# A change to a kernel

A Trainium2 kernel in raw Bass. Each change is traced through the code before it is run; then its result is given, and at the end why.

## The inputs

From the reference program:

~~~python
kernel_name = 'mk_perceiver_d2_seqx_r8_18cf1c'
~~~

The reference program's inputs, by name, type and shape:

~~~text
x: float32 [1, 64, 256]
ctx_512: float32 [1, 6272, 64]
L0_xattn_Wq: float32 [256, 256]
L0_xattn_Wkv_expand: float32 [512, 64]
L0_xattn_Wout: float32 [256, 256]
L0_attn_gamma: float32 [256]
L0_attn_beta: float32 [256]
L0_attn_W_in: float32 [1024, 256]
L0_attn_W_out: float32 [256, 512]
L0_attn_dt: float32 [512]
L0_ffn_Wg: float32 [8, 256, 256]
L0_ffn_Wu: float32 [8, 256, 256]
L0_ffn_Wd: float32 [8, 256, 256]
L0_ffn_Ga: float32 [2, 256, 64]
L0_ffn_Gb: float32 [2, 64, 256]
L0_ffn_Ua: float32 [2, 256, 64]
L0_ffn_Ub: float32 [2, 64, 256]
L0_ffn_Da: float32 [2, 256, 64]
L0_ffn_Db: float32 [2, 64, 256]
L0_ffn_Wr: float32 [256, 8]
L0_ffn_temperature: float32 [1]
L1_xattn_Wq: float32 [2048, 256]
L1_xattn_w_kc_q: float32 [16, 128, 192]
L1_xattn_w_kc_kv: float32 [16, 128, 64]
L1_xattn_W_qr: float32 [16, 192, 64]
L1_xattn_W_kr: float32 [16, 64, 64]
L1_xattn_Wo: float32 [256, 2048]
L1_attn_W_attn: float32 [256, 768]
L1_attn_b_attn: float32 [768]
L1_attn_W_proj: float32 [256, 256]
L1_attn_b_proj: float32 [256]
L1_ffn_router_w: float32 [32, 256]
L1_ffn_w_gate: float32 [32, 256, 96]
L1_ffn_w_up: float32 [32, 256, 96]
L1_ffn_w_down: float32 [32, 96, 256]
~~~

## The kernel

This version passes the check below. Parts that the changes do not touch are left out, as marked.

~~~python
from contextlib import ExitStack
import math
import numpy as np
import concourse.bass as bass
from concourse import mybir
F32 = mybir.dt.float32
F32R = mybir.dt.float32r
BF16 = mybir.dt.bfloat16
ALU = mybir.AluOpType
ACT = mybir.ActivationFunctionType
AX = mybir.AxisListType.X
P = 128
S = 64
D = 256
DC = D // P
EPS = 1e-5
FMAX = float(np.finfo(np.float32).max)
HUGE = 1e30
A_HD, A_NH = 16, 16
B_INNER = 512
C_E, C_F, C_R, C_LORA = 8, 256, 64, 2
GOLDEN_CENTER = 1.0 / math.e
GOLDEN_LOWER = 0.5 - math.log(4.0 / 3.0)
GOLDEN_UPPER = 0.5
CTX, L = 6272, 64
NT = CTX // P
X_H, X_K, X_CQ, X_R = 16, 128, 192, 64
X_HALF = X_CQ // 2
E_HD, E_NH = 8, 32
F_E, F_K, F_I = 32, 8, 96
GRP = 2
GH = X_H // GRP
GQ = GH * S
QT = GQ // P
BODY = 7
NPASS = NT // BODY
KGROUPS = -(-NT // 4)
KEYS_FIRST = 4
KEYS_HALF = 8
KEYS_LAST = 11
CHUNK = BODY * P
HALF = CHUNK // 2
HALVES = ((0, 4), (4, BODY))
F_STEPS = F_E // 4
BANK = 512
C_ID, C_ADDA, C_CAPA, C_ADDE, C_CAPE, C_PAR, C_BLKA, C_BLKE, C_ROPE, C_ONE, C_NH = (
    0, 128, 192, 256, 320, 384, 386, 394, 410, 666, 667)
C_N = 672
# ... lines 49 to 70 left out
def rope(length, dim, each=2):
    inv = (1.0 / np.float32(10000.0) ** (np.arange(0, dim, 2, dtype=np.float32) / np.float32(dim)))
    f = np.arange(length, dtype=np.float32)[:, None] * inv.astype(np.float32)[None, :]
    return (np.repeat(np.sin(f), each, axis=-1).astype(np.float32),
            np.repeat(np.cos(f), each, axis=-1).astype(np.float32))
SLOT = (0, 1, 2, 0, 1, 2, 1)
SLOT_AGE = (4, 2, 4, 3, 3, 3, 2)
SPLIT = (0, 1, 2, 3, 0, 1, 2)
SPLIT_AGE = (3, 3, 3, 7, 4, 4, 4)
C_PAIR = (1, 2, 3, 0)
QK_BANK = (5, 3, 4, 5)
QHK_BANK = (6, 7)
QBIG_BANK = ((2, 3), (3, 0))
Q_BANK = (2, 3)
FOLDS_FIRST = 4
FOLD_BANK = (1, 2)
MAX_BANK = (6, 7, 4, 5)
LOW_POOL = (3, 4)
LAG = 2
MAX_AFTER = (1, 1, 1, 1, 1, 1, 2)
NORMS = ("a", "b", "b2", "c", "d", "e", "f")
def low_parts(g, i, j):
    if g == 0 and j in LOW_POOL:
        return "probs_low_pool", i * len(LOW_POOL) + (LOW_POOL.index(j) + 1)
    each = BODY - len(LOW_POOL)
    if g == 0:
        return "probs_low", i * each + (1 + sum(k not in LOW_POOL for k in range(j)))
    return "probs_low", i * BODY + (each * NPASS + j + 1)
W = dict(start=11, xT=4, d_xT=8, a_softmax=3, a_probs=3, a_o=2, a_oT=2, b_norm=10, b_gate=4, c_norm=13,
         max=7, q_rope=4, d_norm=10, max_row=4, den=5, e_norm=13, e_softmax=14, e_probs=1, e_o=2, e_oT=2, f_norm=11)
LOADS = dict(x=1, cst=1, actx=2, awkv=1, awq=1, awo=1, b=3, bw=2, cgu_first=1, lora=3, cgu=1, cdown=1, ctx=1,
             rope=1, wr=2, wo=2, wq=1, kcq=1, fwr=1, ebias=2, ew=2, fgu=1, fdown=1)
def build(nc, dram, out):
    with ExitStack() as ctx:
        base = -(-nc.sbuf_base // 64) * 64
        width = (nc.sbuf_usable_end - base) // 4 - 16
        ctx.enter_context(nc.sbuf_tensor("arena", [P, width], F32))
        def at(name, col, shape, dtype=F32):
            assert col + math.prod(shape[1:]) <= width, name
            return nc.alloc_sbuf_tensor_at(name, shape, dtype, offset=base + 4 * col)
# ... lines 111 to 118 left out
        R9 = 45952
        R10 = 49024
        VEC = R10 + C_N + 3 * D + 2 * P
        WORK = VEC + 512
# ... lines 123 to 154 left out
        probs = at("probs", R7, [P, 3, GQ])
        st_hl = at("st_hl", R7 + 1536, [P, CHUNK], F32R)
        st_h1 = at("st_h1", R7 + 2432, [P, CHUNK], F32R)
        q_hh = at("q_hh", R7 + 3328, [P, X_H * S], F32R)
        q_lm = at("q_lm", R7 + 4352, [P, X_H * S], F32R)
        probs_h = at("probs_h", R7 + 5376, [P, 4, GQ], F32R)
        probs_l = at("probs_l", R7 + 7424, [P, 4, GQ], F32R)
        x_wqr = at("x_wqr", R8, [P, X_H // 2, X_CQ])
        x_wkr = at("x_wkr", R8 + 1536, [P, X_H // 2, L])
        lora_in = at("lora_in", R8 + 2048, [P, DC, C_LORA, 2, C_R])
        lora_mid = at("lora_mid", R8 + 2560, [P, DC, C_LORA, C_R])
        lora_out = at("lora_out", R8 + 2816, [P, 3, D])
        c_mid = at("c_mid", R8, [P, 4, C_F])
        c_midT = at("c_midT", R8 + 1024, [P, 4, 2, P])
        b_win = at("b_win", R9, [P, DC, 2 * B_INNER])
        b_wout = at("b_wout", R9 + 2048, [P, B_INNER // P, D])
        ctx_un = at("ctx_un", R9, [L + 1, GRP, GQ])
        ctx_n = at("ctx_n", R9 + 1024, [L, GRP, GQ])
        den_diag = at("den_diag", R9 + 2048, [P, QT, P])
        key_max = at("key_max", R9 + 2560, [P, QT, 2 * NPASS])
        q_max = at("q_max", R9 + 2616, [P, QT])
        q_max_split = at("q_max_split", R9 + 2632, [P, QT, 2], F32R)
        den_inv = at("den_inv", R9 + 2624, [P, QT])
        f_wr = at("f_wr", R9 + 2640, [P, DC, F_E])
        e_bv = at("e_bv", R9 + 2704, [P, D])
        cst = at("cst", R10, [P, C_N])
        res = at("res", R10 + C_N, [S, D])
        nrm = at("nrm", R10 + C_N + D, [S, D])
# ... lines 183 to 187 left out
        b_z = at("b_z", WORK + 1024, [P, 4, S])
        st_kvh = at("st_kvh", WORK, [P, BODY, L + 1], F32R)
        st_kv = at("st_kv", WORK + 1024, [P, BODY, L])
        st_kvl = at("st_kvl", WORK + 512, [P, BODY, L + 1], F32R)
# ... lines 192 to 197 left out
        ident = cst[:, C_ID:C_ID + P]
        rope_q = cst[0:X_HALF, C_ROPE:C_ROPE + 4 * S].rearrange("p (n s) -> p n s", n=4)
        used = [0]
        def cols(w, rows=P):
            used[0] += w
            assert used[0] <= 512
            return vec[0:rows, used[0] - w:used[0]]
# ... lines 205 to 219 left out
        ps = ctx.enter_context(nc.psum_tensor("ps", [P, 8 * BANK], F32))
        def bank(b, n=BANK, start=0, rows=slice(0, P)):
            return ps[rows, b * BANK + start:b * BANK + start + n]
        sems = {}
        def ev(name):
            if name not in sems:
                sems[name] = ctx.enter_context(nc.semaphore(name))
            return sems[name]
        def loaded(eng, name):
            eng.wait_ge(ev("ld_" + name), 16 * LOADS[name])
        steps = {"dve": 0}
        def mark(ins):
            steps["dve"] += 1
            ins.then_inc(ev("dve_step"), 1)
            return steps["dve"]
        def link(eng, ins):
            eng.wait_ge(ev("dve_step"), mark(ins))
# ... lines 237 to 243 left out
        def _(sp):
            def load(name, dst, src):
                sp.dma_start(dst, src).then_inc(ev("ld_" + name), 16)
# ... lines 247 to 275 left out
            load("ebias", e_bp[:, :], dram["e_bp"].partition_broadcast(S))
            sp.wait_ge(ev("q_low"), GRP)
            sp.wait_ge(ev("wo_fold_psum"), X_H // 2)
            load("ew", e_w[:, :, :], dram["e_w"])
# ... lines 280 to 286 left out
        def _(pool):
            def norm_scale(t):
                pool.wait_ge(ev("variance"), 1 + NORMS.index(t))
                pool.tensor_tensor(rstd, var_eps, cst[0:S, C_NH:C_NH + 1], ALU.pow).then_inc(ev("rstd"), 1)
            loaded(pool, "cst")
            norm_scale("a")
# ... lines 293 to 299 left out
            pool.tensor_tensor(kv[:, :, :].rearrange("p t (f e) -> p t f e", e=2), pairs,
                               cos.unsqueeze(3).broadcast_to([P, NT, half, 2]), ALU.mult).then_inc(ev("rope_cos"), 1)
            for a, b in ((0, half), (half, 0)):
                pool.tensor_tensor(
# ... lines 304 to 332 left out
            def pool_low(i, j):
                pool.wait_ge(ev("probs"), i * BODY + (j + 1))
                pool.tensor_tensor(probs_l[:, SPLIT[j], :], probs[:, SLOT[j], :], probs_h[:, SPLIT[j], :].bitcast(F32),
                                   ALU.subtract).then_inc(ev("probs_low_pool"), 1)
# ... lines 337 to 353 left out
        def _(act):
            def softmax_exp(t):
                sc, nh = att[t]["sc"], att[t]["nh"]
                for u in range(2):
                    hs = slice(u * nh // 2, (u + 1) * nh // 2)
                    act.wait_ge(ev(t + "_shifted"), u + 1)
                    act.activation(sc[:, hs, :], sc[:, hs, :], ACT.Exp).then_inc(ev(t + "_exp"), 1)
            def probs_turned(t):
                pairs = att[t]["nh"] // 2
                for u in range(2):
                    act.wait_ge(ev(t + "_probsT_psum"), u + 1)
                    act.activation(att[t]["pt"][:, u * pairs // 2:(u + 1) * pairs // 2, :],
                                   bank(6 + u, pairs // 2 * P).rearrange("p (j q) -> p j q", j=pairs // 2),
                                   ACT.Copy).then_inc(ev(t + "_probsT"), 1)
            act.wait_ge(ev("dt_min"), 1)
            act.activation(dt_e, dt_col, ACT.Exp, bias=dt_min, scale=-1.0).then_inc(ev("dt_exp"), 1)
            act.activation(dt_row[:, :], dt_row[:, :], ACT.Exp, bias=dt_min, scale=-1.0,
                           accum_out=dt_sum).then_inc(ev("dt_exp"), 1)
# ... lines 372 to 374 left out
            for n in range(4):
# ... lines 376 to 379 left out
                act.activation(x_qk[:, n // 2, 8 * (n % 2):8 * (n % 2) + 8, :],
                               bank(QK_BANK[n], rows=slice(0, X_HALF)).rearrange("p (h d) -> p h d", h=8),
                               ACT.Copy).then_inc(ev("qk_fold"), 1)
            act.wait_ge(ev("c_logits"), 1)
            act.wait_ge(ev("temp_inv"), 1)
            act.activation(inh, bank(1, C_E), ACT.Sigmoid, scale=temp_inv).then_inc(ev("c_inh"), 1)
            act.preload_act_table(ACT.Exp)
            act.wait_ge(ev("c_dist"), 1)
            act.activation(w_zone, dist, ACT.Exp, scale=-1.0 / 0.1).then_inc(ev("c_exp"), 1)
            act.activation(fallback[:, 0:C_E], dist, ACT.Exp, scale=-1.0 / 0.3).then_inc(ev("c_exp"), 1)
            act.preload_act_table(ACT.Silu)
            act.wait_ge(ev("qk_fold_psum"), 4)
            for j in range(C_E // 2):
                if j == C_E // 2 - 1:
                    act.wait_ge(ev("lora_x_psum"), 1)
                    act.activation(lora_x[:, :, :], bank(6, 2 * S).rearrange("p (q s) -> p q s", q=2),
                                   ACT.Copy).then_inc(ev("lora_x"), 1)
                act.wait_ge(ev("c_gu"), j + 1)
                act.activation(c_mid[:, j, :], bank(2 + j, C_F), ACT.Silu).then_inc(ev("c_silu"), 1)
            act.preload_act_table(ACT.Exp)
            def keys_high(n):
                w = min(4, NT - 4 * n) * P
                act.wait_ge(ev("keysT"), n + 1)
                act.activation(keys[0:L, n * BANK:n * BANK + w], bank(n % 2, w, rows=slice(0, L)),
                               ACT.Copy).then_inc(ev("keys_high"), 1)
            for n in range(2):
                act.wait_ge(ev("c_midT_psum"), n + 1)
                act.activation(c_midT[:, 2 * n:2 * n + 2, :, :],
                               bank(2 + n).rearrange("p (j f q) -> p j f q", j=2, f=2),
                               ACT.Copy).then_inc(ev("c_midT"), 1)
            act.wait_ge(ev("lora_m_psum"), 1)
            act.activation(lora_m[:, :], bank(7, S), ACT.Copy).then_inc(ev("lora_m"), 1)
            for n in range(KEYS_HALF):
                keys_high(n)
            for n in range(2):
                act.wait_ge(ev("qhk_psum"), n + 1)
                act.activation(qhk[:, 8 * n:8 * n + 8, :], bank(QHK_BANK[n]).rearrange("p (h s) -> p h s", h=8),
                               ACT.Copy).then_inc(ev("qhk"), 1)
                if n == 0:
                    for k in range(KEYS_HALF, KEYS_LAST):
                        keys_high(k)
            def queries_high(g):
                q, at_q = bank(Q_BANK[g], GQ, rows=slice(0, L)), slice(g * GQ, (g + 1) * GQ)
                act.wait_ge(ev("q_psum"), g + 1)
                act.activation(q_hh[0:L, at_q], q, ACT.Copy).then_inc(ev("q_high"), 1)
                act.activation(q_hh[L:2 * L, at_q], q, ACT.Copy).then_inc(ev("q_high"), 1)
            queries_high(0)
            for n in range(KEYS_LAST, KGROUPS):
                keys_high(n)
            for n in range(X_H // 2):
                if n == FOLDS_FIRST:
                    queries_high(1)
                act.wait_ge(ev("wo_fold_psum"), n + 1)
                act.activation(x_wo[0:L, 2 * n:2 * n + 2, :],
                               bank(FOLD_BANK[n % 2], rows=slice(0, L)).rearrange("p (h d) -> p h d", h=2),
                               ACT.Copy).then_inc(ev("wo_fold"), 1)
            for g in range(GRP):
                def exps(i):
                    for j in range(BODY):
                        t = i * BODY + (g * NT + j)
                        scores = bank(1 + SLOT[j], GQ)
                        act.wait_ge(ev("scores"), t + 1)
                        if not (isinstance(t, int) and t < SPLIT_AGE[j]):
                            act.wait_ge(ev("weighted"), t + (1 - SPLIT_AGE[j]))
                        act.activation(probs_h[:, SPLIT[j], :], scores, ACT.Exp).then_inc(ev("probs_high"), 1)
                        if not (isinstance(t, int) and t < SLOT_AGE[j]):
                            last = j - SLOT_AGE[j]
                            if last >= 0:
                                name, n = low_parts(g, i, last)
                            elif isinstance(i, int) and i == 0:
                                name, n = low_parts(g - 1, NPASS - 1, last + BODY)
                            else:
                                name, n = low_parts(g, i - 1, last + BODY)
                            act.wait_ge(ev(name), n)
                        act.activation(probs[:, SLOT[j], :], scores, ACT.Exp).then_inc(ev("probs"), 1)
                exps(0)
                with act.Fori(1, NPASS) as i:
                    exps(i)
                act.wait_ge(ev("weighted"), (g + 1) * NT)
                act.activation(ctx_un[:, g, :], bank(4 * g, GQ, rows=slice(0, L + 1)),
                               ACT.Copy).then_inc(ev("ctx_un"), 1)
            softmax_exp("e")
            probs_turned("e")
            act.wait_ge(ev("f_shift"), 1)
            act.activation(f_exp, bank(1, F_E), ACT.Exp, bias=f_shift).then_inc(ev("f_exp"), 1)
            act.preload_act_table(ACT.Silu)
            for u in range(F_STEPS):
# ... lines 467 to 473 left out
        def _(dve):
            def norm(t, src, dst):
                link(dve, dve.bn_stats(stats, src))
                link(dve, dve.bn_aggr(mean_var, stats))
                dve.tensor_scalar(var_eps, mean_var[:, 1:2], EPS, None, ALU.add).then_inc(ev("variance"), 1)
                dve.wait_ge(ev("rstd"), 1 + NORMS.index(t))
                dve.tensor_scalar(dst, src, mean_var[:, 0:1], rstd, ALU.subtract,
                                  ALU.mult).then_inc(ev("norm"), 1)
            def turned_twice(t, b=0):
                dve.wait_ge(ev(t + "_xT_psum"), 1)
                src = bank(b, 2 * S).rearrange("p (c s) -> p c s", c=DC).unsqueeze(2)
                dve.tensor_copy(xT[:, :, :, :], src.broadcast_to([P, DC, 2, S])).then_inc(ev(t + "_xT"), 1)
            def head_blocks(t):
                a = att[t]
# ... lines 488 to 507 left out
            def queries(t):
                dve.wait_ge(ev(t + "_q_psum"), 1)
                if t == "e":
                    for c in range(DC):
                        dve.tensor_scalar(qT[:, c, :], bank(3, S, c * S), e_bias[:, c:c + 1], att[t]["scale"],
                                          ALU.add, ALU.mult).then_inc(ev(t + "_q"), 1)
                else:
                    dve.tensor_scalar(qT, bank(3, DC * S).rearrange("p (c s) -> p c s", c=DC), att[t]["scale"], None,
                                      ALU.mult).then_inc(ev(t + "_q"), 1)
# ... lines 517 to 520 left out
                def each(v, hs):
                    return v[:, hs].unsqueeze(2).broadcast_to([P, half, S])
# ... lines 523 to 543 left out
            def add_halves(done, count, b, last):
                dve.wait_ge(ev(done), count)
                link(dve, dve.tensor_tensor(res[:, :], bank(b, D, rows=slice(0, S)), res[:, :], ALU.add))
                ins = dve.tensor_tensor(res[:, :], bank(b, D, rows=slice(S, 2 * S)), res[:, :], ALU.add)
                if last:
                    ins.then_inc(ev("result"), 1)
                else:
                    link(dve, ins)
# ... lines 552 to 559 left out
            dve.tensor_reduce(dt_min, dt_row[:, :], AX, ALU.min).then_inc(ev("dt_min"), 1)
            dve.reciprocal(temp_inv, temp).then_inc(ev("temp_inv"), 1)
            softmax("a")
            dve.wait_ge(ev("dt_exp"), 2)
# ... lines 564 to 576 left out
            dve.wait_ge(ev("b_proj"), 1)
            dve.tensor_scalar(b_clip[:, :, :], proj, -15.0, 15.0, ALU.max, ALU.min).then_inc(ev("b_clipped"), 1)
            link(dve, dve.tensor_tensor(b_z[:, :, :], proj[:, 0:4, :],
                                        dt_w.unsqueeze(2).broadcast_to([P, 4, S]), ALU.mult))
# ... lines 581 to 593 left out
            link(dve, dve.tensor_scalar(dist, inh, GOLDEN_CENTER, None, ALU.subtract))
            dve.scalar_tensor_tensor(dist, dist, -1.0, dist, ALU.mult, ALU.max).then_inc(ev("c_dist"), 1)
            dve.wait_ge(ev("c_zone"), 1)
            link(dve, dve.scalar_tensor_tensor(zone, inh, GOLDEN_UPPER, zone, ALU.is_le, ALU.mult))
# ... lines 598 to 618 left out
            for j in range(C_E // 2):
                dve.wait_ge(ev("c_silu"), j + 1)
                dve.scalar_tensor_tensor(c_mid[:, j, :], c_mid[:, j, :], w_c[:, C_PAIR[j]:C_PAIR[j] + 1], bank(2 + j, C_F, C_F),
                                         ALU.mult, ALU.mult).then_inc(ev("c_mid"), 1)
            def keys_low(n):
                w = min(4, NT - 4 * n) * P
                dve.wait_ge(ev("keys_high"), n + 1)
                dve.tensor_tensor(keys[L:2 * L, n * BANK:n * BANK + w], bank(n % 2, w, rows=slice(0, L)),
                                  keys[0:L, n * BANK:n * BANK + w].bitcast(F32),
                                  ALU.subtract).then_inc(ev("keys_low"), 1)
            for n in range(2):
                keys_low(n)
            add_halves("c_sum", 1, 4, False)
            def rotate(n):
                hs = slice(8 * n, 8 * n + 8)
                def tab(k):
                    return rope_q[:, k, :].unsqueeze(1).broadcast_to([X_HALF, 8, S])
                lo, hi = (bank(b, rows=slice(0, X_HALF)).rearrange("p (h s) -> p h s", h=8) for b in QBIG_BANK[n])
                dve.wait_ge(ev("qbig_psum"), n + 1)
                dve.tensor_tensor(q_lo[:, hs, :], lo, tab(0), ALU.mult).then_inc(ev("q_rot"), 1)
                dve.tensor_tensor(q_hi[:, hs, :], hi, tab(1), ALU.mult).then_inc(ev("q_rot"), 1)
                dve.tensor_tensor(q_hi_sin[:, hs, :], hi, tab(2), ALU.mult).then_inc(ev("q_rot"), 1)
                dve.tensor_tensor(q_lo_sin[:, hs, :], lo, tab(3), ALU.mult).then_inc(ev("q_rot"), 1)
                dve.wait_ge(ev("q_rot"), 4 * (n + 1))
                dve.tensor_tensor(q_lo[:, hs, :], q_lo[:, hs, :], q_hi_sin[:, hs, :],
                                  ALU.subtract).then_inc(ev("q_roped"), 1)
                dve.tensor_tensor(q_hi[:, hs, :], q_hi[:, hs, :], q_lo_sin[:, hs, :],
                                  ALU.add).then_inc(ev("q_roped"), 1)
            norm("d", res[:, :], nrm[:, :])
            for n in range(2, KEYS_FIRST):
                keys_low(n)
            turned_twice("d", 5)
            for n in range(KEYS_FIRST, KEYS_HALF + 1):
                keys_low(n)
            dve.memset(st_h1[L:L + 2, :].bitcast(F32), 1.0).then_inc(ev("st_ones"), 1)
            rotate(0)
            for n in range(KEYS_HALF + 1, KGROUPS):
                keys_low(n)
            def queries_low(g):
                at_q = slice(g * GQ, (g + 1) * GQ)
                dve.wait_ge(ev("q_high"), 2 * (g + 1))
                dve.tensor_tensor(q_lm[0:L, at_q], bank(Q_BANK[g], GQ, rows=slice(0, L)),
                                  q_hh[0:L, at_q].bitcast(F32), ALU.subtract).then_inc(ev("q_low"), 1)
            def stage(g, i, half):
                a, b = HALVES[half]
                src = bass.ds(i * CHUNK + a * P, (b - a) * P) if not isinstance(i, int) else \
                    slice(i * CHUNK + a * P, i * CHUNK + b * P)
                free = i * BODY + (g * NT - (BODY - b))
                if not isinstance(free, int) or free > 0:
                    dve.wait_ge(ev("scores"), free)
                dve.tensor_copy(st_hl[:, a * P:b * P], keys[:, src].bitcast(F32)).then_inc(ev("staged"), 1)
                dve.tensor_copy(st_h1[0:L, a * P:b * P], keys[0:L, src].bitcast(F32)).then_inc(ev("staged"), 1)
            def maximum(g, i, m):
                n = i * 2 * QT + (g * 2 * QT * NPASS + m)
                j, k = m // 2, m % 2
                dst = key_max[:, j, bass.ds(i * 2 + k, 1)] if not isinstance(i, int) else \
                    key_max[:, j, 2 * i + k:2 * i + k + 1]
                dve.wait_ge(ev("max_scores"), n + 1)
                dve.tensor_reduce(dst, bank(MAX_BANK[m % 4], HALF), AX, ALU.max).then_inc(ev("key_max"), 1)
            def low(g, i, j):
                if g == 0 and j in LOW_POOL:
                    return
                t = i * BODY + (g * NT + j)
                dve.wait_ge(ev("probs"), t + 1)
                dve.tensor_tensor(probs_l[:, SPLIT[j], :], probs[:, SLOT[j], :],
                                  probs_h[:, SPLIT[j], :].bitcast(F32), ALU.subtract).then_inc(ev("probs_low"), 1)
            def shift(g):
                dve.wait_ge(ev("key_max"), (g + 1) * 2 * QT * NPASS)
                link(dve, dve.tensor_reduce(q_max[:, :], key_max[:, :, :], AX, ALU.max))
                link(dve, dve.tensor_copy(q_max_split[:, :, 0], q_max[:, :]))
                dve.tensor_tensor(q_max_split[:, :, 1], q_max[:, :], q_max_split[:, :, 0].bitcast(F32),
                                  ALU.subtract).then_inc(ev("q_max"), 1)
                dve.wait_ge(ev("q_max_row"), g + 1)
                dve.tensor_scalar(q_lm[L:L + 2, g * GQ:(g + 1) * GQ], bank(5, GQ, rows=slice(L, L + 2)), -1.0,
                                  None, ALU.mult).then_inc(ev("q_shift"), 1)
            def invert_sums(g):
                dve.wait_ge(ev("den_psum"), g + 1)
                if g:
                    dve.wait_ge(ev("den_row"), g)
                link(dve, dve.reciprocal(den_inv[:, 0:QT], bank(5, QT)))
                dve.tensor_tensor(den_diag[:, :, :], ident.unsqueeze(1).broadcast_to([P, QT, P]),
                                  den_inv[:, 0:QT].unsqueeze(2).broadcast_to([P, QT, P]),
                                  ALU.mult).then_inc(ev("den_diag"), 1)
            def weigh(g):
                dve.wait_ge(ev("den_row"), g + 1)
                dve.tensor_tensor(ctx_n[:, g, :], bank(6, GQ, rows=slice(0, L)), ctx_un[0:L, g, :],
                                  ALU.mult).then_inc(ev("ctx_n"), 1)
            for m in range(2):
                maximum(0, 0, m)
            queries_low(0)
            for m in range(2, 4):
                maximum(0, 0, m)
            rotate(1)
            for m in range(4, 4 * QT):
                maximum(0, m // (2 * QT), m % (2 * QT))
            queries_low(1)
            with dve.Fori(2, NPASS) as i:
                for m in range(2 * QT):
                    maximum(0, i, m)
            stage(0, 0, 0)
            shift(0)
            for g in range(GRP):
                def turn(i):
                    m = 0
                    for j in range(BODY):
                        if j == 1:
                            stage(g, i, 1)
                        if j == 5 and not (isinstance(i, int) and i == NPASS - 1):
                            stage(g, i + 1, 0)
                        low(g, i, j)
                        if g + 1 < GRP:
                            for _ in range(MAX_AFTER[j]):
                                maximum(g + 1, i, m)
                                m += 1
                        if g and isinstance(i, int) and i == 0:
                            if j == 3:
                                invert_sums(g - 1)
                            if j == 4:
                                weigh(g - 1)
                turn(0)
                with dve.Fori(1, NPASS - 1) as i:
                    turn(i)
                turn(NPASS - 1)
                if g + 1 < GRP:
                    stage(g + 1, 0, 0)
                    shift(g + 1)
            invert_sums(GRP - 1)
            weigh(GRP - 1)
            add_halves("d_sum", GRP, 7, False)
            norm("e", res[:, :], nrm[:, :])
            loaded(dve, "ebias")
            link(dve, dve.tensor_tensor(res[:, :], res[:, :], e_bp[:, :], ALU.add))
            turned_twice("e")
            queries("e")
# ... lines 753 to 783 left out
        def _(pe):
            def keep_warm(n, b):
                for _ in range(n):
                    pe.matmul(bank(b), warm_data[:, :], warm_data[:, :].unsqueeze(1).broadcast_to([P, BANK // P, P]),
                              start=True, stop=True)
            def turn_x(t, src, norm, b=0, warm=(0, 7)):
                pe.wait_ge(ev("norm"), 1 + NORMS.index(norm))
                for c in range(DC):
                    ins = pe.transpose(bank(b, S, c * S), src[:, c * P:(c + 1) * P], ident[0:S, 0:S])
                ins.then_inc(ev(t + "_xT_psum"), 1)
                keep_warm(*warm)
            def mask_scores(t):
                add = cst[:, att[t]["add"]:att[t]["add"] + S].unsqueeze(1).broadcast_to([P, BANK // S, S])
                for k in range(att[t]["nh"] * S // BANK):
                    pe.matmul(bank(4 + k), ident, add, start=True, stop=False)
            def small_attention(t):
                a = att[t]
                nh, hd, pt = a["nh"], a["hd"], a["pt"]
                pairs = nh // 2
                pe.wait_ge(ev(t + "_q"), DC if t == "e" else 1)
                for c in range(DC):
                    pe.wait_ge(ev(t + "_kbd"), c + 1)
# ... lines 806 to 829 left out
                pe.wait_ge(ev(t + "_o"), 1)
                pe.transpose(bank(1, P), oT[:, :], ident).then_inc(ev(t + "_oT_psum"), 1)
                keep_warm(W[t + "_oT"], 3)
                pe.wait_ge(ev(t + "_oT"), 1)
# ... lines 834 to 839 left out
            def fold_keys(n):
                half, hh = n // 2, n % 2
                r = slice(hh * S, hh * S + S)
                loaded(pe, "wr")
                for h in range(8):
                    ins = pe.matmul(bank(QK_BANK[n], L, h * L, rows=slice(0, X_HALF)),
                                    x_wqr[r, h, half * X_HALF:(half + 1) * X_HALF], x_wkr[r, h, :],
                                    start=True, stop=True)
                ins.then_inc(ev("qk_fold_psum"), 1)
# ... lines 849 to 856 left out
            pe.matmul(bank(2, D), a_ctx[:, :, :].rearrange("p e s -> p (e s)"), a_wkv[:, D:2 * D],
                      start=True, stop=True).then_inc(ev("a_v_psum"), 1)
            loaded(pe, "cst")
            turn_x("a", nrm, "a")
# ... lines 861 to 921 left out
            def turn_keys(n):
                if n >= 2:
                    pe.wait_ge(ev("keys_low"), n - 1)
                for t in range(4 * n, min(4 * n + 4, NT)):
                    ins = pe.transpose(bank(n % 2, P, (t % 4) * P, rows=slice(0, L)), kv[:, t, :], ident)
                ins.then_inc(ev("keysT"), 1)
# ... lines 928 to 964 left out
            def first_queries(g, keys):
                for h in range(GH):
                    for d in range(DC):
                        col = (g * GH + h) * X_K
                        ins = pe.matmul(bank(QHK_BANK[g], S, h * S), x_wq[:, d, col:col + X_K], xT[:, d, 0, :],
                                        start=(d == 0), stop=(d == DC - 1))
                    if h == GH - 1:
                        ins.then_inc(ev("qhk_psum"), 1)
                    if h % 2 and keys + h // 2 < (KEYS_LAST if g else KEYS_HALF):
                        turn_keys(keys + h // 2)
            def wide_queries(g):
                pe.wait_ge(ev("qhk"), g + 1)
                for h in range(GH):
                    for half in range(2):
                        ins = pe.matmul(bank(QBIG_BANK[g][half], S, h * S, rows=slice(0, X_HALF)),
                                        x_kcq[:, g * GH + h, half * X_HALF:(half + 1) * X_HALF],
                                        qhk[:, g * GH + h, :], start=True, stop=True)
                ins.then_inc(ev("qbig_psum"), 1)
            def last_queries(g):
                pe.wait_ge(ev("q_roped"), 2 * (g + 1))
                for h in range(g * GH, (g + 1) * GH):
                    for half, q in ((0, q_lo), (1, q_hi)):
                        ins = pe.matmul(bank(Q_BANK[g], S, (h % GH) * S, rows=slice(0, L)), x_qk[:, half, h, :],
                                        q[:, h, :], start=(half == 0), stop=(half == 1))
                ins.then_inc(ev("q_psum"), 1)
            first_queries(0, KEYS_FIRST)
            turn_keys(KEYS_HALF)
# ... lines 992 to 997 left out
            pe.wait_ge(ev("qhk"), 2)
            def max_scores(g, i, m):
                n = i * 2 * QT + (g * 2 * QT * NPASS + m)
                j, k = m // 2, m % 2
                if not isinstance(n, int) or n >= 4:
                    pe.wait_ge(ev("key_max"), n - 3)
                src = bass.ds(i * CHUNK + k * HALF, HALF) if not isinstance(i, int) else \
                    slice(i * CHUNK + k * HALF, i * CHUNK + (k + 1) * HALF)
                pe.matmul(bank(MAX_BANK[m % 4], HALF), q_hh[:, g * GQ + j * P:g * GQ + (j + 1) * P], keys[:, src],
                          start=True, stop=True).then_inc(ev("max_scores"), 1)
            def max_row(g):
                pe.wait_ge(ev("q_max"), g + 1)
                for j in range(QT):
                    ins = pe.matmul(bank(5, P, j * P, rows=slice(L, L + 2)), q_max_split[:, j, :].bitcast(F32), ident,
                                    start=True, stop=True)
                ins.then_inc(ev("q_max_row"), 1)
            def sums(g):
                pe.wait_ge(ev("ctx_un"), g + 1)
                for n in range(QT):
                    ins = pe.matmul(bank(5, 1, n), ctx_un[L:L + 1, g, n * P:(n + 1) * P],
                                    cst[L:L + 1, C_ONE:C_ONE + 1], start=True, stop=True)
                ins.then_inc(ev("den_psum"), 1)
            def sums_row(g):
                pe.wait_ge(ev("den_diag"), g + 1)
                pe.matmul(bank(6, GQ, rows=slice(0, L)), cst[:, C_ONE:C_ONE + 1].broadcast_to([P, L]),
                          den_diag[:, :, :].rearrange("p j q -> p (j q)"), start=True,
                          stop=True).then_inc(ev("den_row"), 1)
            def output(g):
                pe.wait_ge(ev("ctx_n"), g + 1)
                for h in range(GH):
                    r = slice((h % 2) * S, (h % 2) * S + S)
                    ins = pe.matmul(bank(7, D, rows=r), ctx_n[:, g, h * S:(h + 1) * S], x_wo[0:L, g * GH + h, :],
                                    start=(g == 0 and h < 2), stop=(g == GRP - 1 and h >= GH - 2))
                ins.then_inc(ev("d_sum"), 1)
            def fold_output(n):
                if n >= 2:
                    pe.wait_ge(ev("wo_fold"), n - 1)
                for h in range(2):
                    ins = pe.matmul(bank(FOLD_BANK[n % 2], D, h * D, rows=slice(0, L)), x_kckv[:, 2 * n + h, :],
                                    x_wo[:, 2 * n + h, :], start=True, stop=True)
                ins.then_inc(ev("wo_fold_psum"), 1)
            pe.wait_ge(ev("q_high"), 2)
            for m in range(2):
                max_scores(0, 0, m)
            pe.wait_ge(ev("keys_low"), KGROUPS)
            wide_queries(1)
            for m in range(2, 4):
                max_scores(0, 0, m)
            loaded(pe, "wo")
            pe.wait_ge(ev("q_low"), 1)
            for k in range(FOLDS_FIRST):
                fold_output(k)
                max_scores(0, 0, 4 + k)
            last_queries(1)
            for m in range(4):
                max_scores(0, 1, m)
            for k in range(FOLDS_FIRST, X_H // 2):
                fold_output(k)
                max_scores(0, 1, k)
            with pe.Fori(2, NPASS) as i:
                for m in range(2 * QT):
                    max_scores(0, i, m)
            pe.wait_ge(ev("wo_fold"), X_H // 2)
            pe.wait_ge(ev("q_low"), GRP)
            keep_warm(W["max"], 1)
            max_row(0)
            keep_warm(W["max_row"], 1)
            for g in range(GRP):
                at_q = slice(g * GQ, (g + 1) * GQ)
                def weight(t, i, j, first, last):
                    acc, p_h, p_l = bank(4 * g, GQ, rows=slice(0, L + 1)), probs_h[:, SPLIT[j], :], probs_l[:, SPLIT[j], :]
                    pe.wait_ge(ev("probs_high"), t + 1)
                    pe.matmul(acc, st_kvh[:, j, :], p_h, start=first, stop=False)
                    pe.matmul(acc, st_kvl[:, j, :], p_h, start=False, stop=False)
                    name, n = low_parts(g, i, j)
                    pe.wait_ge(ev(name), n)
                    pe.matmul(acc, st_kvh[:, j, :], p_l, start=False, stop=last).then_inc(ev("weighted"), 1)
                def passes(i):
                    first = isinstance(i, int) and i == 0
                    m = 0
                    for j in range(BODY):
                        t = i * BODY + (g * NT + j)
                        if j in (0, 4):
                            pe.wait_ge(ev("staged"), i * 4 + (g * 4 * NPASS + (2 if j == 0 else 4)))
                        if not (isinstance(t, int) and t < SLOT_AGE[j]):
                            pe.wait_ge(ev("probs"), t + (1 - SLOT_AGE[j]))
                        sc = bank(1 + SLOT[j], GQ)
                        pe.matmul(sc, st_hl[:, j * P:(j + 1) * P], q_hh[:, at_q], start=True, stop=False)
                        pe.matmul(sc, st_h1[0:L + 2, j * P:(j + 1) * P], q_lm[0:L + 2, at_q], start=False,
                                  stop=True).then_inc(ev("scores"), 1)
                        if not (first and j < LAG):
                            if (j - LAG) % BODY in (0, 4):
                                pe.wait_ge(ev("kv_staged"), i * 2 + (g * 2 * NPASS + (1 if j == LAG else 2)))
                            weight(t - LAG, i if j >= LAG else i - 1, (j - LAG) % BODY, first and j == LAG, False)
                        if g + 1 < GRP:
                            for _ in range(MAX_AFTER[j]):
                                max_scores(g + 1, i, m)
                                m += 1
                        if g and first:
                            if j == 3:
                                sums(g - 1)
                            if j == 4:
                                sums_row(g - 1)
                            if j == 6:
                                output(g - 1)
                pe.wait_ge(ev("q_shift"), g + 1)
                if g == 0:
                    pe.wait_ge(ev("st_ones"), 1)
                    pe.wait_ge(ev("kv_ones"), 2)
                passes(0)
                with pe.Fori(1, NPASS) as i:
                    passes(i)
                for j in range(BODY - LAG, BODY):
                    weight(g * NT + NT - BODY + j, NPASS - 1, j, False, j == BODY - 1)
                if g + 1 < GRP:
                    max_row(g + 1)
            sums(GRP - 1)
            keep_warm(W["den"], 6)
            sums_row(GRP - 1)
            output(GRP - 1)
            keep_warm(W["e_norm"], 6)
            turn_x("e", nrm, "e")
            mask_scores("e")
            loaded(pe, "ew")
            pe.wait_ge(ev("e_xT"), 1)
            for name, b, col in (("q", 3, 0), ("k", 1, D)):
# ... lines 1124 to 1143 left out
            def gate_up(u):
                if u >= 2:
                    pe.wait_ge(ev("f_mid"), 2 * u - 2)
                for d in range(DC):
                    for e in range(2):
                        ins = pe.matmul(bank(2 + u % 2, 4 * F_I, rows=slice(e * S, e * S + S)), xT[:, d, 0, :],
                                        l1_gu[:, d, 2 * u + e, :], start=(d == 0), stop=(d == DC - 1))
                ins.then_inc(ev("f_gu"), 1)
            def turn_mid(u):
                if u >= 2:
                    pe.wait_ge(ev("f_midT"), u - 1)
                for j in range(2):
                    pe.wait_ge(ev("f_mid"), 2 * u + j + 1)
                    ins = pe.transpose(bank(6 + u % 2, P, j * P, rows=slice(0, F_I)), f_mid[:, u % 2, j, :], ident)
                ins.then_inc(ev("f_midT_psum"), 1)
            def down(u):
                pe.wait_ge(ev("f_midT"), u + 1)
                for j in range(2):
                    for e in range(2):
                        ins = pe.matmul(bank(0, D, rows=slice(e * S, e * S + S)), f_midT[:, u % 2, j, e * S:e * S + S],
                                        l1_down[:, 4 * u + 2 * j + e, :], start=(u + j == 0),
                                        stop=(u == F_STEPS - 1 and j == 1))
                ins.then_inc(ev("f_down"), 1)
# ... lines 1167 to 1174 left out
def kernel(**inputs):
# ... lines 1176 to 1178 left out
    def rows(w):
        return w.reshape((w.shape[0] // P, P) + w.shape[1:]).swapaxes(0, 1)
    def halves(w):
        n = w.shape[0] // 2
        return w.reshape(2, n, *w.shape[1:]).transpose(0, 2, 1, 3).reshape(2 * w.shape[1], n, w.shape[2])
# ... lines 1184 to 1225 left out
    dram = {k: nc.dram_tensor(k, v.shape, F32, kind="ExternalInput").ap() for k, v in data.items()}
    out = nc.dram_tensor("out", (S, D), F32, kind="ExternalOutput").ap()
# ... lines 1228 to 1231 left out
~~~

## The check

Each version is built for the chip and then run in the instruction-level simulator with its race detector on. The run must end, and the outputs must be finite and agree with the reference within bounds. A version can fail by a data race, a semaphore race, a deadlock, NaN or inf, wrong values, a read of memory that it has not written, or a refusal by the build. The simulator fills memory that was never written with NaN and refuses most reads of bytes that still belong to an earlier tile.

## Change 1, to the kernel above

~~~diff
--- before.py
+++ after.py
@@ -82,7 +82,7 @@
 QHK_BANK = (6, 7)
 QBIG_BANK = ((2, 3), (3, 0))
 Q_BANK = (2, 3)
-FOLDS_FIRST = 4
+FOLDS_FIRST = 5
 FOLD_BANK = (1, 2)
 MAX_BANK = (6, 7, 4, 5)
 LOW_POOL = (3, 4)
@@ -97,7 +97,7 @@
         return "probs_low", i * each + (1 + sum(k not in LOW_POOL for k in range(j)))
     return "probs_low", i * BODY + (each * NPASS + j + 1)
 W = dict(start=11, xT=4, d_xT=8, a_softmax=3, a_probs=3, a_o=2, a_oT=2, b_norm=10, b_gate=4, c_norm=13,
-         max=7, q_rope=4, d_norm=10, max_row=4, den=5, e_norm=13, e_softmax=14, e_probs=1, e_o=2, e_oT=2, f_norm=11)
+         max=7, next_max=5, q_rope=4, d_norm=10, max_row=1, den=4, e_norm=13, e_softmax=14, e_probs=1, e_o=2, e_oT=2, f_norm=11)
 LOADS = dict(x=1, cst=1, actx=2, awkv=1, awq=1, awo=1, b=3, bw=2, cgu_first=1, lora=3, cgu=1, cdown=1, ctx=1,
              rope=1, wr=2, wo=2, wq=1, kcq=1, fwr=1, ebias=2, ew=2, fgu=1, fdown=1)
 def build(nc, dram, out):
@@ -170,7 +170,6 @@
         b_wout = at("b_wout", R9 + 2048, [P, B_INNER // P, D])
         ctx_un = at("ctx_un", R9, [L + 1, GRP, GQ])
         ctx_n = at("ctx_n", R9 + 1024, [L, GRP, GQ])
-        den_diag = at("den_diag", R9 + 2048, [P, QT, P])
         key_max = at("key_max", R9 + 2560, [P, QT, 2 * NPASS])
         q_max = at("q_max", R9 + 2616, [P, QT])
         q_max_split = at("q_max_split", R9 + 2632, [P, QT, 2], F32R)
@@ -396,7 +395,6 @@
                                    ACT.Copy).then_inc(ev("lora_x"), 1)
                 act.wait_ge(ev("c_gu"), j + 1)
                 act.activation(c_mid[:, j, :], bank(2 + j, C_F), ACT.Silu).then_inc(ev("c_silu"), 1)
-            act.preload_act_table(ACT.Exp)
             def keys_high(n):
                 w = min(4, NT - 4 * n) * P
                 act.wait_ge(ev("keysT"), n + 1)
@@ -409,20 +407,21 @@
                                ACT.Copy).then_inc(ev("c_midT"), 1)
             act.wait_ge(ev("lora_m_psum"), 1)
             act.activation(lora_m[:, :], bank(7, S), ACT.Copy).then_inc(ev("lora_m"), 1)
-            for n in range(KEYS_HALF):
+            for n in range(KEYS_HALF - 1):
                 keys_high(n)
             for n in range(2):
                 act.wait_ge(ev("qhk_psum"), n + 1)
                 act.activation(qhk[:, 8 * n:8 * n + 8, :], bank(QHK_BANK[n]).rearrange("p (h s) -> p h s", h=8),
                                ACT.Copy).then_inc(ev("qhk"), 1)
                 if n == 0:
-                    for k in range(KEYS_HALF, KEYS_LAST):
+                    for k in range(KEYS_HALF - 1, KEYS_LAST):
                         keys_high(k)
             def queries_high(g):
                 q, at_q = bank(Q_BANK[g], GQ, rows=slice(0, L)), slice(g * GQ, (g + 1) * GQ)
                 act.wait_ge(ev("q_psum"), g + 1)
                 act.activation(q_hh[0:L, at_q], q, ACT.Copy).then_inc(ev("q_high"), 1)
-                act.activation(q_hh[L:2 * L, at_q], q, ACT.Copy).then_inc(ev("q_high"), 1)
+                if g:
+                    act.activation(q_hh[L:2 * L, at_q], q, ACT.Copy).then_inc(ev("q_high_twice"), 1)
             queries_high(0)
             for n in range(KEYS_LAST, KGROUPS):
                 keys_high(n)
@@ -433,6 +432,7 @@
                 act.activation(x_wo[0:L, 2 * n:2 * n + 2, :],
                                bank(FOLD_BANK[n % 2], rows=slice(0, L)).rearrange("p (h d) -> p h d", h=2),
                                ACT.Copy).then_inc(ev("wo_fold"), 1)
+            act.preload_act_table(ACT.Exp)
             for g in range(GRP):
                 def exps(i):
                     for j in range(BODY):
@@ -645,18 +645,19 @@
                 dve.tensor_tensor(q_hi[:, hs, :], q_hi[:, hs, :], q_lo_sin[:, hs, :],
                                   ALU.add).then_inc(ev("q_roped"), 1)
             norm("d", res[:, :], nrm[:, :])
-            for n in range(2, KEYS_FIRST):
-                keys_low(n)
             turned_twice("d", 5)
-            for n in range(KEYS_FIRST, KEYS_HALF + 1):
+            for n in range(2, KEYS_HALF + 1):
                 keys_low(n)
             dve.memset(st_h1[L:L + 2, :].bitcast(F32), 1.0).then_inc(ev("st_ones"), 1)
             rotate(0)
             for n in range(KEYS_HALF + 1, KGROUPS):
+                if n == KEYS_LAST:
+                    dve.wait_ge(ev("q_high"), 1)
+                    dve.tensor_copy(q_hh[L:2 * L, 0:GQ], q_hh[0:L, 0:GQ].bitcast(F32)).then_inc(ev("q_high_twice"), 1)
                 keys_low(n)
             def queries_low(g):
                 at_q = slice(g * GQ, (g + 1) * GQ)
-                dve.wait_ge(ev("q_high"), 2 * (g + 1))
+                dve.wait_ge(ev("q_high"), g + 1)
                 dve.tensor_tensor(q_lm[0:L, at_q], bank(Q_BANK[g], GQ, rows=slice(0, L)),
                                   q_hh[0:L, at_q].bitcast(F32), ALU.subtract).then_inc(ev("q_low"), 1)
             def stage(g, i, half):
@@ -695,19 +696,14 @@
                 dve.wait_ge(ev("den_psum"), g + 1)
                 if g:
                     dve.wait_ge(ev("den_row"), g)
-                link(dve, dve.reciprocal(den_inv[:, 0:QT], bank(5, QT)))
-                dve.tensor_tensor(den_diag[:, :, :], ident.unsqueeze(1).broadcast_to([P, QT, P]),
-                                  den_inv[:, 0:QT].unsqueeze(2).broadcast_to([P, QT, P]),
-                                  ALU.mult).then_inc(ev("den_diag"), 1)
+                dve.reciprocal(den_inv[:, 0:QT], bank(5, QT)).then_inc(ev("den_inv"), 1)
             def weigh(g):
                 dve.wait_ge(ev("den_row"), g + 1)
                 dve.tensor_tensor(ctx_n[:, g, :], bank(6, GQ, rows=slice(0, L)), ctx_un[0:L, g, :],
                                   ALU.mult).then_inc(ev("ctx_n"), 1)
-            for m in range(2):
+            for m in range(4):
                 maximum(0, 0, m)
             queries_low(0)
-            for m in range(2, 4):
-                maximum(0, 0, m)
             rotate(1)
             for m in range(4, 4 * QT):
                 maximum(0, m // (2 * QT), m % (2 * QT))
@@ -723,8 +719,11 @@
                     for j in range(BODY):
                         if j == 1:
                             stage(g, i, 1)
-                        if j == 5 and not (isinstance(i, int) and i == NPASS - 1):
-                            stage(g, i + 1, 0)
+                        if j == 5:
+                            if not (isinstance(i, int) and i == NPASS - 1):
+                                stage(g, i + 1, 0)
+                            elif g + 1 < GRP:
+                                stage(g + 1, 0, 0)
                         low(g, i, j)
                         if g + 1 < GRP:
                             for _ in range(MAX_AFTER[j]):
@@ -740,7 +739,6 @@
                     turn(i)
                 turn(NPASS - 1)
                 if g + 1 < GRP:
-                    stage(g + 1, 0, 0)
                     shift(g + 1)
             invert_sums(GRP - 1)
             weigh(GRP - 1)
@@ -1018,10 +1016,11 @@
                                     cst[L:L + 1, C_ONE:C_ONE + 1], start=True, stop=True)
                 ins.then_inc(ev("den_psum"), 1)
             def sums_row(g):
-                pe.wait_ge(ev("den_diag"), g + 1)
-                pe.matmul(bank(6, GQ, rows=slice(0, L)), cst[:, C_ONE:C_ONE + 1].broadcast_to([P, L]),
-                          den_diag[:, :, :].rearrange("p j q -> p (j q)"), start=True,
-                          stop=True).then_inc(ev("den_row"), 1)
+                pe.wait_ge(ev("den_inv"), g + 1)
+                for j in range(QT):
+                    ins = pe.matmul(bank(6, P, j * P, rows=slice(0, L)), den_inv[:, j:j + 1].broadcast_to([P, L]), ident,
+                                    start=True, stop=True)
+                ins.then_inc(ev("den_row"), 1)
             def output(g):
                 pe.wait_ge(ev("ctx_n"), g + 1)
                 for h in range(GH):
@@ -1036,24 +1035,27 @@
                     ins = pe.matmul(bank(FOLD_BANK[n % 2], D, h * D, rows=slice(0, L)), x_kckv[:, 2 * n + h, :],
                                     x_wo[:, 2 * n + h, :], start=True, stop=True)
                 ins.then_inc(ev("wo_fold_psum"), 1)
-            pe.wait_ge(ev("q_high"), 2)
-            for m in range(2):
+            pe.wait_ge(ev("q_high"), 1)
+            pe.wait_ge(ev("q_high_twice"), 1)
+            for m in range(4):
                 max_scores(0, 0, m)
             pe.wait_ge(ev("keys_low"), KGROUPS)
             wide_queries(1)
-            for m in range(2, 4):
-                max_scores(0, 0, m)
             loaded(pe, "wo")
             pe.wait_ge(ev("q_low"), 1)
             for k in range(FOLDS_FIRST):
                 fold_output(k)
-                max_scores(0, 0, 4 + k)
+                if 4 + k < 2 * QT:
+                    max_scores(0, 0, 4 + k)
+            for m in range(2):
+                max_scores(0, 1, m)
             last_queries(1)
-            for m in range(4):
+            for m in range(2, 4):
                 max_scores(0, 1, m)
             for k in range(FOLDS_FIRST, X_H // 2):
+                max_scores(0, 1, k - 1)
                 fold_output(k)
-                max_scores(0, 1, k)
+            max_scores(0, 1, 2 * QT - 1)
             with pe.Fori(2, NPASS) as i:
                 for m in range(2 * QT):
                     max_scores(0, i, m)
@@ -1072,18 +1074,21 @@
                     name, n = low_parts(g, i, j)
                     pe.wait_ge(ev(name), n)
                     pe.matmul(acc, st_kvh[:, j, :], p_l, start=False, stop=last).then_inc(ev("weighted"), 1)
+                def scores_begin(i, j):
+                    t = i * BODY + (g * NT + j)
+                    if j in (0, 4):
+                        pe.wait_ge(ev("staged"), i * 4 + (g * 4 * NPASS + (2 if j == 0 else 4)))
+                    if not (isinstance(t, int) and t < SLOT_AGE[j]):
+                        pe.wait_ge(ev("probs"), t + (1 - SLOT_AGE[j]))
+                    pe.matmul(bank(1 + SLOT[j], GQ), st_hl[:, j * P:(j + 1) * P], q_hh[:, at_q], start=True, stop=False)
                 def passes(i):
                     first = isinstance(i, int) and i == 0
                     m = 0
                     for j in range(BODY):
                         t = i * BODY + (g * NT + j)
-                        if j in (0, 4):
-                            pe.wait_ge(ev("staged"), i * 4 + (g * 4 * NPASS + (2 if j == 0 else 4)))
-                        if not (isinstance(t, int) and t < SLOT_AGE[j]):
-                            pe.wait_ge(ev("probs"), t + (1 - SLOT_AGE[j]))
-                        sc = bank(1 + SLOT[j], GQ)
-                        pe.matmul(sc, st_hl[:, j * P:(j + 1) * P], q_hh[:, at_q], start=True, stop=False)
-                        pe.matmul(sc, st_h1[0:L + 2, j * P:(j + 1) * P], q_lm[0:L + 2, at_q], start=False,
+                        if not (first and j <= LAG):
+                            scores_begin(i, j)
+                        pe.matmul(bank(1 + SLOT[j], GQ), st_h1[0:L + 2, j * P:(j + 1) * P], q_lm[0:L + 2, at_q], start=False,
                                   stop=True).then_inc(ev("scores"), 1)
                         if not (first and j < LAG):
                             if (j - LAG) % BODY in (0, 4):
@@ -1100,6 +1105,8 @@
                                 sums_row(g - 1)
                             if j == 6:
                                 output(g - 1)
+                for j in range(LAG + 1):
+                    scores_begin(0, j)
                 pe.wait_ge(ev("q_shift"), g + 1)
                 if g == 0:
                     pe.wait_ge(ev("st_ones"), 1)
@@ -1110,7 +1117,10 @@
                 for j in range(BODY - LAG, BODY):
                     weight(g * NT + NT - BODY + j, NPASS - 1, j, False, j == BODY - 1)
                 if g + 1 < GRP:
+                    pe.wait_ge(ev("key_max"), (g + 2) * 2 * QT * NPASS - 3)
+                    keep_warm(W["next_max"], 6)
                     max_row(g + 1)
+                    keep_warm(W["max_row"], 6)
             sums(GRP - 1)
             keep_warm(W["den"], 6)
             sums_row(GRP - 1)
~~~

### Trace

1. Hunks in order.
- FOLDS_FIRST 4→5. W gains next_max=5, with max_row=1 and den=4.
- den_diag removed.
- Exp table preload moved after the wo_fold loop.
- keys_high split at KEYS_HALF-1, touching banks 0/1 and qhk banks 6/7.
- queries_high: one q_high each. The second copy runs on ACT only for g=1, on new semaphore q_high_twice.
- DVE: keys_low(2), (3) after turned_twice("d"); copy of q_hh[64:128, 0:512] at n==11; queries_low waits q_high g+1.
- invert_sums gives den_inv; four maxima before queries_low(0); stage(1,0,0) moved to j==5 of the last turn.
- PE: sums_row is four matmuls into bank 6; max_scores/fold order changed; scores_begin for j=0..2 before q_shift (banks 1,2,3); key_max wait and warm matmuls in bank 6.

2. Constants: NT=49, NPASS=7, KGROUPS=13, GQ=512, QT=4, so 8 maxima per pass, 56 per group. The table preload matters only to Exp. ACT `Copy` sits in every set as filler, per the Trainium skill's ScalarE page, and the preload still precedes exps(0).

3. Does the keys_high split stall? first_queries(0, 4) issues turn_keys(4), (5), (6), then increments qhk_psum at h=7 before turn_keys(7). ACT does keys_high(0..6), needing keysT 7, then waits qhk_psum 1. Neither needs keys_high(7). turn_keys(8) waits keys_low 7, which needs keys_high 7, already done. No cycle.

4. keys_low(2), (3) now follow turned_twice("d"), which waits d_xT_psum. turn_keys(3) waits keys_low 2, met by n=0,1. turn_keys(4) waits 3 and lies inside first_queries, which needs xT. So the d transpose cannot need keys_low 3. Bank 0 is rewritten by turn_keys(4) only behind that wait. The lines between 928 and 964 are left out.

5. DVE at n==11: `dve.wait_ge(ev("q_high"), 1)` after keys_low(10). ACT queries_high(0) precedes keys_high(11), so keys_low(11) already depended on it. turn_keys(12) waits keys_low 11, met by n=0..10. The copy has one SBUF input at partition 0 and output at 64, F32 view to F32R of already rounded data; legal and exact.

6. Is q_high_twice raced, since DVE and ACT both increment it? PE waits `q_high_twice` 1 before max_scores. ACT's increment is behind q_psum 2, produced by last_queries(1), later in PE order. So only the DVE increment can meet the wait.

7. Early max_scores(0,0,2..3) write banks 4,5. Bank 4 was read by add_halves("c_sum") and bank 5 by turned_twice("d"), both before xT feeds the queries. They read keys columns 0..895, groups 0 and 1, complete by then. Banks 6,7 are behind `qhk` 2. DVE takes four maxima, then queries_low(0), then rotate(1). PE issues wide_queries(1) before waiting q_low 1. No mutual wait.

8. Folds: k=0..4 with max m=4..7. fold_output(1) reuses bank 2 after q_low 1 and ACT's only read. max_scores(0,1,0) is n=8, waits key_max 5; DVE reaches it after rotate(1), whose qbig_psum 2 is issued. (0,1,1) waits 6. last_queries(1) waits q_roped 4 and writes bank 3 after rotate(1) read it. Then m=2,3; k=5,6,7 give m=4,5,6; finally m=7. Eight in order. fold_output(7) waits wo_fold 6; ACT reaches that after queries_high(1), whose q_psum 2 is already issued.

9. Can DVE queries_low(1) read bank 3 while ACT makes its second copy? Its wait is now only q_high 2, and the second copy increments another semaphore. The skill's PSUM page says ACT and DVE reads of one bank and quadrant collide. But DVE first completes maxima through n=15. max_scores(0,1,7) is issued after fold_output(7), behind `wo_fold` 6, which is n=5's increment. ACT runs queries_high(1) at n==5 before that activation, and the ACT queue is strict FIFO. Both copies are finished: ordered through PE.

10. Who orders q_hh[64:128, 512:1024] before PE? Its first PE read is max_scores(1,0,0) in passes(0). PE waits `wo_fold` 8 beforehand, later than the second copy on ACT. The same wait frees bank 3 from ACT; q_low 2 frees it from DVE.

11. scores_begin, g=0: waits staged 2; stage(0,0,0) precedes shift(0) on DVE, so no cycle with max_row. q_hh group 0 is covered. Warm matmuls in bank 1 precede its start=True. Banks 1,2,3 each hold one open group, and the closing matmul in passes(0) has start=False. For j=3, SLOT 0 waits probs 1, so bank 1 was read. Of the score matmuls' operands only st_h1 needs the ones, and those waits still precede the closing matmuls.

12. g=1: staged target 30. Pass 6's second half gives 28; stage(1,0,0) gives 30. Its wait is scores 46, covering t=42..45, exactly the tiles in columns 0..511. DVE at j=5 has finished the lows that PE needs for those scores. The probs waits are 46, 49 and 48, the last users t=45, 48, 47 of slots 0,1,2. A middle trip, i=3, is unchanged: scores_begin runs before each closing matmul, with the same waits.

13. next_max: waits key_max 112-3=109, meaning n=108 is reduced. n=108 is m=4, bank 6, the last user of bank 6. All 112 max_scores are issued by then. Warm writes in bank 6 are free. max_row(1) in bank 5 waits q_max 2. The following warm matmuls touch bank 6 only, while DVE reads 5.

14. sums_row: lhsT is den_inv[:, j] broadcast [128,64], rhs ident [128,128]; output[l,q]=den_inv[q] in columns j*128. Both operands are fp32 SBUF. Repeated start=True clears bits only, and nothing accumulates later. invert_sums(1) waits den_row 1 before rewriting den_inv. The removed link ordered only a DVE reader that is gone. Removing den_diag frees space.

15. Unseen waits on q_high in left-out lines cannot be judged. Forecast: the version should pass. The riskiest new access is queries_low(1) reading bank 3 beside ACT's second copy, closed by fold_output(7)'s `pe.wait_ge(ev("wo_fold"), n - 1)` preceding `max_scores(0, 1, 2 * QT - 1)`.

Verdict before the run: it passes the check (chance of passing: 85 in 100).

### Result

The version passed the check.

## Why change 1 passed

A near version failed with a data race:

~~~text
PsumBankConflict: PSUM bank conflict (core 0): Activation READ(ps) and the earlier DVE READ(ps) both use PSUM bank 2, partitions 0-31, and nothing orders them: the earlier instruction is DVE instruction #99 and engine Activation is only synchronized with DVE instructions through #96.
Prior Instruction I-890 : DVE TensorCopy wait:S[q_psum]>=1 out=[dt.float32r@q_hh_86_set+65536:[[1024, 64], [1, 512]]] in=[dt.float32@ps_set+1024:[[4096, 64], [1, 512]]]  update:S[q_high_twice]++1
[cut]
~~~

From that version to this one (the hunks that bear on the fault; 4 others are left out):

~~~diff
--- before.py
+++ after.py
@@ -653,7 +653,6 @@
             for n in range(KEYS_HALF + 1, KGROUPS):
                 if n == KEYS_LAST:
-                    dve.wait_ge(ev("q_psum"), 1)
-                    dve.tensor_copy(q_hh[L:2 * L, 0:GQ],
-                                    bank(Q_BANK[0], GQ, rows=slice(0, L))).then_inc(ev("q_high_twice"), 1)
+                    dve.wait_ge(ev("q_high"), 1)
+                    dve.tensor_copy(q_hh[L:2 * L, 0:GQ], q_hh[0:L, 0:GQ].bitcast(F32)).then_inc(ev("q_high_twice"), 1)
                 keys_low(n)
             def queries_low(g):
~~~

The easiest place to break is the duplicate of group 0's queries, which moves from ACT to DVE. `queries_high(0)` on ACT reads PSUM bank 2 (`Q_BANK[0]`) once `q_psum` reaches 1.

The near version's DVE copy waited on the same `q_psum` and also read `bank(Q_BANK[0], GQ, rows=slice(0, L))`. Two engines could then read bank 2 with no order between them. The message shows a DVE TensorCopy, I-890, with `wait:S[q_psum]>=1` and `update:S[q_high_twice]++1`, against an Activation read of bank 2. The Activation instruction is not named; it is likely the one in `queries_high(0)`.

This version has `dve.wait_ge(ev("q_high"), 1)`. That increment is attached to ACT's only group 0 read of the bank. The source is now `q_hh[0:L, 0:GQ].bitcast(F32)` in SBUF, so the copy leaves PSUM alone and reads finished bytes.

The deciding rule is in the message and on the Trainium skill's PSUM page: ACT and DVE may not be in one bank and quadrant together, two reads included.

Group 1 keeps ACT's second copy. `queries_low(1)` follows the maxima through n=15. That `max_scores` is issued after `fold_output(7)`, whose wait for `wo_fold` 6 comes after both ACT copies from bank 3.

The trace in hindsight. The forecast was right. Step 5 decided it for the line the near version lacked: it quotes `dve.wait_ge(ev("q_high"), 1)` and notes an SBUF input, though it does not name the bank 2 conflict this avoids. Step 8 adds that ACT reads bank 2 only once for group 0. Step 9 closes the like risk in bank 3.

Recounted: key_max 109 covers n=108 in bank 6; staged 28 then 30; scores 46; probs 46, 49 and 48; `wo_fold` 6 at n=5.

Step 4 leaned partly on left-out lines for the d transpose, and step 15 left open unseen waits on `q_high`. The pass settles both for the simulator. Behaviour on the chip is not run.

To carry over. When a copy out of PSUM moves to another engine, check that its wait follows the first engine's last read of that bank, not only the matmul that filled it; two reads already conflict.
